# A change to a kernel

A Trainium2 kernel in raw Bass. Each change is traced through the code before it is run; then its result is given, and at the end why.

## The inputs

From the reference program:

~~~python
kernel_name = 'mk_macaron_d1_jaxref_r8_9a9d88'
~~~

The reference program's inputs, by name, type and shape:

~~~text
L0_attn_X: float32 [16, 256, 256]
L0_attn_Wq: float32 [256, 512]
L0_attn_Wk: float32 [256, 256]
L0_attn_Wv: float32 [256, 256]
L0_attn_Wo: float32 [512, 256]
L0_ffn_w_norm: float32 [256]
L0_ffn_w_router: float32 [256, 32]
L0_ffn_w_gate: float32 [32, 256, 176]
L0_ffn_w_up: float32 [32, 256, 176]
L0_ffn_w_down: float32 [32, 176, 256]
L0_ffn_sw_gate: float32 [256, 704]
L0_ffn_sw_up: float32 [256, 704]
L0_ffn_sw_down: float32 [704, 256]
L0_ffn_w_shared_gate: float32 [256, 1]
~~~

## The kernel

This version passes the check below. Parts that the changes do not touch are left out, as marked.

~~~python
from contextlib import ExitStack
import numpy as np
import concourse.bass as bass
from concourse import mybir
ACT = mybir.ActivationFunctionType
ALU = mybir.AluOpType
AX = mybir.AxisListType
F32 = mybir.dt.float32
F32R = mybir.dt.float32r
BF16 = mybir.dt.bfloat16
I32 = mybir.dt.int32
U32 = mybir.dt.uint32
NT = 32
NB = 8
D = 256
E = 32
F = 176
FS = 704
ROW = 264
TRASH = 4096
WEC = 1216
WSC = 1408
COST = {}
LATENCY = {"pe": 0.2, "act": 0.14, "dve": 0.13, "pool": 0.07, "to pe": 0.06, "to act": 0.0, "to dve": 0.0, "to pool": 0.02}
TABLES = {"silu": "silu", "es": "silu", "ex": "exp", "exp": "exp"}
OFF = {}
EARLY = (4, 4)
PRI = (10.0, 20.0, 60.0, 30.0, 15.0, 50.0, 52.0, 70.0)
class Queue:
    def __init__(self, name, sem, plan):
        self.name, self.sem, self.plan = name, sem, plan
        self.items, self.count, self.seen, self.clock, self.ready, self.table = [], 0, {}, 0.0, [], None
    def wait(self, keys):
        for key in keys:
            sem, value = self.plan.tokens[key]
            if self.seen.get(sem, 0) < value:
                self.items.append((sem, value))
                self.seen[sem] = value
    def put(self, build, sem, step, done, wait):
        self.items.append((build, sem, step))
    def __call__(self, builds, wait=(), done=None):
        self.wait(wait)
        builds = builds if isinstance(builds, list) else [builds]
        for build in builds[:-1]:
            self.put(build, None, 0, done, wait)
        self.plan.advance(self, wait, done)
        if done is None:
            self.put(builds[-1], None, 0, done, wait)
        else:
            self.count += 1
            self.plan.finish(done, self.sem, self.count, self.clock + LATENCY[self.name])
            self.put(builds[-1], self.sem, 1, done, wait)
    def dma(self, build, wait, done, slot):
        self.wait(wait)
        slot[1] += 16
        self.plan.finish(done, slot[0], slot[1], self.plan.transfer(self, wait, done))
        self.put(build, slot[0], 16, done, wait)
    def when(self, builds, wait, done=None, pri=None):
        self.plan.step(self, lambda: self(builds, wait, done), wait, pri)
    def or_(self, other):
        def when(builds, wait, done=None, pri=None):
            step = lambda: self.plan.chosen(builds, wait, done)
            self.plan.step((self, other), step, wait, pri)
        return when
    def dma_when(self, build, wait, done, slot, pri=None):
        self.plan.step(self, lambda: self.dma(build, wait, done, slot), wait, pri)
    def emit(self, engine):
        for item in self.items:
            if len(item) == 2:
                engine.wait_ge(*item)
            else:
                build, sem, step = item
                ins = build(engine)
                if sem is not None:
                    ins.then_inc(sem, step)
def label(key):
    while isinstance(key, tuple):
        key = key[0]
    return key
class Plan:
    def __init__(self):
        self.tokens, self.time, self.held, self.blocked, self.lanes, self.fresh = {}, {}, {}, {}, {}, []
        self.queues, self.n, self.left, self.pri, self.now, self.bus = [], 0, 0, 50.0, 0.0, 0.0
    def advance(self, queue, wait, done):
        start = max([queue.clock, self.now] + [self.time[k] + LATENCY["to " + queue.name] for k in wait])
        name = label(done)
        table = TABLES.get(name) if queue.name == "act" else None
        if table and table != queue.table:
            queue.table, start = table, start + 1.3
        queue.clock = start + (COST.get((queue.name, name), 0.5) if done is not None else 0.0)
    def transfer(self, queue, wait, done):
        start = max([queue.clock, self.now] + [self.time[k] for k in wait])
        if queue.name == "pool":
            queue.clock = start + 1.04
            return start + 3.2
        queue.clock = start + 0.48
        self.bus = max(self.bus, start + 1.13) + COST.get(("dma", label(done)), 1.0)
        return self.bus + 0.95
    def finish(self, key, sem, value, time):
        if key in self.tokens and key not in self.fresh:
            raise ValueError(f"{key} ends twice")
        self.tokens[key], self.time[key] = (sem, value), time
        self.fresh.append(key)
    def take(self, res):
        keys = self.held.get(res, [])
        if keys is None:
            raise ValueError(f"{res} is still in use at {self.now}")
        self.held[res] = None
        return keys
    def give(self, res, *keys):
        self.held[res] = list(keys)
    def free_at(self, res):
        keys = self.held.get(res, [])
        if keys is None or any(k not in self.time for k in keys):
            return None
        return max([self.time[k] for k in keys], default=0.0)
    def pick(self, *options):
        return min((t, n) for n, t in enumerate(self.free_at(o) for o in options) if t is not None)[1]
    def step(self, queue, fn, needs=(), pri=None, lane=None):
        self.n += 1
        self.left += 1
        queues = queue if isinstance(queue, tuple) else (queue,)
        s = (self.pri if pri is None else pri, self.n, queues, fn, list(needs), lane)
        if lane is not None:
            waiting = self.lanes.setdefault(lane, [])
            waiting.append(s)
            if len(waiting) > 1:
                return
        self.activate(s)
    def activate(self, s):
        for need in s[4]:
            if need[0] not in ("free", "any") and need not in self.tokens:
                self.blocked.setdefault(need, []).append(s)
                return
        for q in s[2]:
            q.ready.append(s)
# ... lines 137 to 150 left out
    def run(self):
        while self.left:
# ... lines 153 to 161 left out
            if best is None:
                waits = [(q.name, s[3].__qualname__.split(".")[-1], n[1:]) for q in self.queues for s in q.ready
                         for n in s[4] if n[0] in ("free", "any")]
                raise ValueError(f"{self.left} steps wait for each other: {waits}, {[k for k in self.blocked]}")
# ... lines 166 to 180 left out
def macaron_kernel(nc, X, ws, wsd, we, wr, wnorm, wqkv, wo, ident_d, iota_d, iotae_d, tri_d, cols_d,
                   sel_d, cs_d, out):
    top = ExitStack()
    bank = top.enter_context(nc.psum_tensor("banks", [128, 8, 512], F32))
    sem = lambda name: top.enter_context(nc.semaphore(name))
    plan = Plan()
    T, take, give = plan.tokens, plan.take, plan.give
    DS = {}
    PE, DVE, ACTQ, POOL, SP = plan.queues = [Queue(n, sem("done_" + n), plan) for n in
                                             ("pe", "dve", "act", "pool", "sp")]
    def slot(name):
        if name not in DS:
            DS[name] = [sem("dma_" + name), 0]
        return DS[name]
    def on(queue, *needs, pri=None, lane=None):
        return lambda fn: plan.step(queue, fn, needs, pri, lane)
    free = lambda *name: ("free", name)
    a_bank = lambda n, *banks: ("any", n, [("bank", b) for b in banks])
    def pick_bank(*banks):
        b = banks[plan.pick(*[("bank", b) for b in banks])]
        return b, take(("bank", b))
    dram = lambda name, shape: nc.dram_tensor("d_" + name, shape, F32, kind="Internal").ap()
    NF = 2
    rows_d = [dram(f"rows{f}", [TRASH + 128, ROW]) for f in range(NF)]
    acc_d = [dram(f"acc{f}", [TRASH + 128, D]) for f in range(NF)]
    ht_d = [dram(f"ht{f}", [NB, 128, 2 * 512]) for f in range(NF)]
# ... lines 207 to 212 left out
        def __init__(self, base):
            self.base = self.at = base
        def __call__(self, name, shape, dt=F32):
            size = int(np.prod(shape[1:])) * (2 if dt == BF16 else 4)
            t = nc.alloc_sbuf_tensor_at(name, shape, dt, offset=self.at)
            self.at += (size + 31) // 32 * 32
            return t
# ... lines 220 to 223 left out
    tri = sb("tri", [128, 128], BF16)
# ... lines 225 to 233 left out
    hf = sb("hf", [128, 2, 512])
    hh = [sb("hh0", [128, 2, 512], F32R)]
    hl = [sb("hl0", [128, 2, 512], F32R)]
# ... lines 237 to 246 left out
    xt = [sb(f"xt{i}", [128, 4, D]) for i in range(2)]
    rw = [sb(f"rw{i}", [128, 4, ROW]) for i in range(2)]
    htf = [sb(f"htf{i}", [128, 2, 512]) for i in range(2)]
    st = sb("st", [128, 4, 6])
# ... lines 251 to 254 left out
    sc = [sb(f"sc{i}", [128, 4, 4]) for i in range(3)]
# ... lines 256 to 282 left out
    zero = Region(sb.at)("zero", [128, ROW])
# ... lines 284 to 337 left out
    stage = sb("stage", [128, 2 * WSC + 6 * D])
    stagec = [sb(f"stagec{i}", [128, 128]) for i in range(2)]
    xt.append(sb("xt2", [128, 4, D]))
    rw.append(sb("rw2", [128, 4, ROW]))
    htf.append(sb("htf2", [128, 2, 512]))
    assert sb.at <= nc.sbuf_usable_end
    astage = Region(base_g)("astage", [128, 3072])
    def load(key, dst, src, name, wait=(), pri=0.0):
        SP.dma_when(lambda e: e.dma_start(dst, src), list(wait), key, slot(name), pri)
    def constants():
        def small():
            for dst, src in [(ident, ident_d), (stagec[0], iota_d), (iotae, iotae_d), (stagec[1], tri_d), (cols, cols_d)]:
                SP.dma(lambda e, dst=dst, src=src: e.dma_start(dst[:, :], src), [], "const", slot("const"))
            SP.dma(lambda e: e.dma_start(wrt[:, :, :].rearrange("p c n -> p (c n)"), wr), [], "const", slot("const"))
            SP.dma(lambda e: e.dma_start(wnb[:, :], wnorm.partition_broadcast(128)), [], "const", slot("const"))
        plan.step(SP, small, [], 0.1)
        DVE.when(lambda e: e.memset(zero[:, :], 0.0), [], "zero", 0.0)
        DVE.when(lambda e: e.memset(ones[:, :], 1.0), [], "ones", 0.0)
        DVE.when([lambda e: e.tensor_copy(iota[:, :], stagec[0][:, :]),
                  lambda e: e.tensor_copy(tri[:, :], stagec[1][:, :])], ["const"], "tri", 1.0)
        S2 = stage[:, 0:2 * WSC].rearrange("p (c n) -> p c n", c=2)
        W2 = ws.rearrange("p (c n) -> p c n", c=2)
        for n, (lo, hi) in enumerate(((0, 512), (512, 1024), (1024, WSC))):
            load(("ws", n), S2[:, :, lo:hi], W2[:, :, lo:hi], f"ws{n}", (), (0.12, 0.2, 0.4)[n])
            ACTQ.when(lambda e, lo=lo, hi=hi: e.activation(wsh[:, :, lo:hi], S2[:, :, lo:hi], ACT.Copy), [("ws", n)],
                      ("wsh", n), 1.0)
            DVE.when(lambda e, lo=lo, hi=hi: e.tensor_tensor(wsl[:, :, lo:hi], S2[:, :, lo:hi], wsh[:, :, lo:hi],
                                                             op=ALU.subtract), [("wsh", n)], ("wsl", n), 20.0)
        D2 = stage[:, 2 * WSC:].rearrange("p (c n) -> p c n", c=6)
        E2 = wsd.rearrange("p (c n) -> p c n", c=6)
        load("wsd", D2, E2, "wsd", (), 0.3)
        for n in range(2):
            c = slice(3 * n, 3 * n + 3)
            ACTQ.when(lambda e, c=c: e.activation(wdh[:, c, :], D2[:, c, :], ACT.Copy), ["wsd"], ("wdh", n), 1.0)
            DVE.when(lambda e, c=c: e.tensor_tensor(wdl[:, c, :], D2[:, c, :], wdh[:, c, :], op=ALU.subtract),
                     [("wdh", n)], ("wdl", n), 20.0)
    def zero_rows(key, dst, n, width):
        src = zero[:, 0:width].unsqueeze(1).to_broadcast([128, n, width])
        SP.dma_when(lambda e: e.dma_start(dst.rearrange("(t p) d -> p t d", p=128), src), ["zero"], key, slot(key), 40.0)
    def rows4(dram_, b):
        return dram_[512 * b:512 * b + 512, :].rearrange("(j p) d -> p j d", p=128)
    def rows2(dram_, n):
        return dram_[256 * n:256 * n + 256, :].rearrange("(j p) d -> p j d", p=128)
    def rsqrt_steps(k, a_, y_, t_, last=None, wait=()):
        ai, yi = a_.bitcast(I32), y_.bitcast(I32)
        DVE.when(lambda e: e.tensor_scalar(yi, ai, 1, None, op0=ALU.logical_shift_right), [k("var")], k("yi"))
        DVE.when(lambda e: e.tensor_scalar(yi, yi, -1, 0x5F3759DF, op0=ALU.mult, op1=ALU.add), [k("yi")], k("y0"))
        for it in range(3):
            y = k(f"y{it}")
            o, w, d = (last or y_, list(wait), k("rstd")) if it == 2 else (y_, [], k(f"y{it + 1}"))
            DVE.when(lambda e: e.tensor_tensor(t_, y_, y_, op=ALU.mult), [y], k(f"sq{it}"))
            DVE.when(lambda e: e.scalar_tensor_tensor(t_, t_, -0.5, a_, op0=ALU.mult, op1=ALU.mult), [k(f"sq{it}")],
                     k(f"sh{it}"))
            DVE.when(lambda e, o=o: e.scalar_tensor_tensor(o, t_, 1.5, y_, op0=ALU.add, op1=ALU.mult),
                     [k(f"sh{it}")] + w, d)
    spare = DVE.or_(POOL)
    def pre(f, b, x_dram, pri):
        i = b % len(xt)
        X_, W_, H_, S_ = xt[i], rw[i], htf[i], sc[i]
        k = lambda name: (name, f, b)
        fr = lambda *name: ("free", name + (f,))
        taken = lambda *name: take(name + (f,))
        given = lambda name, *keys: give(name + (f,), *keys)
        stage_ = lambda queue, name, *needs: on(queue, *needs, pri=pri, lane=(name, f))
        ready = [] if f == 0 else [("x2d", 2 * b), ("x2d", 2 * b + 1)]
        @on(SP, fr("xt", i), *ready, pri=pri if f or b > 1 else (-1.0, 0.15)[b], lane=("load_x", f))
        def load_x():
            SP.dma(lambda e: e.dma_start(X_[:, :, :], rows4(x_dram, b)), taken("xt", i) + ready, k("x"),
                   slot(f"x{i}"))
        @stage_(DVE, "stats", k("x"), fr("stat"))
        def stats():
            DVE([lambda e, j=j: e.bn_stats(st[:, j, :], X_[:, j, :]) for j in range(4)], [k("x")] + taken("stat"),
                k("st"))
            DVE.when([lambda e, j=j: e.bn_aggr(mv[:, j, :], st[:, j, :]) for j in range(4)], [k("st")], k("mv"))
            DVE.when([lambda e: e.tensor_scalar(a8[:, 0, :], mv[:, :, 1], 1e-5, None, op0=ALU.add),
                      lambda e: e.tensor_scalar(a8[:, 1, :], mv[:, :, 1], 1.0 + 1e-6, 1e-11, op0=ALU.mult,
                                                op1=ALU.add)], [k("mv")], k("var"))
            rsqrt_steps(k, a8[:, :, :], y8[:, :, :], t8[:, :, :])
        @stage_(DVE, "coefficients", fr("sc", i), fr("rw", i), k("rstd"))
        def coefficients():
            w, w_rw = taken("sc", i), taken("rw", i)
            DVE([lambda e: e.tensor_tensor(t8[:, :, :], y8[:, :, :], mv[:, :, 0].unsqueeze(1).to_broadcast([128, 2, 4]),
                                           op=ALU.mult),
                 lambda e: e.tensor_copy(S_[:, 0, :], y8[:, 1, :]),
                 lambda e: e.tensor_scalar(S_[:, 2, :], y8[:, 0, :], 0.5, 1.0, op0=ALU.mult, op1=ALU.add)],
                [k("rstd")] + w, k("mr"))
            DVE.when([lambda e: e.tensor_scalar(S_[:, 1, :], t8[:, 1, :], -1.0, None, op0=ALU.mult),
                      lambda e: e.tensor_scalar(S_[:, 3, :], t8[:, 0, :], -0.5, None, op0=ALU.mult)], [k("mr")],
                     k("sc"))
            given(("stat",), k("sc"))
            for j in range(4):
                scale = POOL.or_(DVE) if b == 0 else POOL.when
                scale(lambda e, j=j: e.tensor_scalar(W_[:, j, 0:D], X_[:, j, :], S_[:, 0, j:j + 1],
                                                     S_[:, 1, j:j + 1], op0=ALU.mult, op1=ALU.add),
                      [k("sc")] + w_rw, k(("hn", j)), pri)
                scale(lambda e, j=j: e.tensor_tensor(W_[:, j, 0:D], W_[:, j, 0:D], wnb[:, :], op=ALU.mult),
                      [k(("hn", j)), "const"], k(("h", j)), pri)
            for j in range(4):
                POOL.when(lambda e, j=j: e.tensor_scalar(X_[:, j, :], X_[:, j, :], S_[:, 2, j:j + 1],
                                                         S_[:, 3, j:j + 1], op0=ALU.mult, op1=ALU.add),
                          [k(("hn", j))], k(("res", j)), pri + 0.5)
            res = [k(("res", j)) for j in range(4)]
            given(("sc", i), *res)
            SP.dma_when(lambda e: e.dma_start(rows4(acc_d[f], b), X_[:, :, :]), res, k("acc"), slot(f"res{i}"))
            given(("xt", i), k("acc"), k("mv"))
        @stage_(PE, "features", fr("htf", i), a_bank(2, 5, 6, 7), *[k(("h", j)) for j in range(4)])
        def features():
            w = taken("htf", i)
            for c in range(2):
                bk, wb = pick_bank(5, 6, 7)
                PE([lambda e, c=c, j=j, bk=bk: e.transpose(bank[:, bk, 128 * j:128 * j + 128],
                                                           W_[:, j, 128 * c:128 * c + 128], ident[:, :])
                    for j in range(4)], [k(("h", j)) for j in range(4)] + wb + ["const"], k(("hT", c)))
                ACTQ.when(lambda e, c=c, bk=bk: e.activation(H_[:, c, :], bank[:, bk, :], ACT.Copy),
                          [k(("hT", c))] + w, k(("htf", c)))
                give(("bank", bk), k(("htf", c)))
            if b:
                SP.dma_when(lambda e: e.dma_start(ht_d[f][b], H_[:, :, :].rearrange("p c n -> p (c n)")),
                            [k(("htf", 0)), k(("htf", 1))], k("ht"), slot(f"ht{i}"))
        over = lambda x: x.unsqueeze(2).to_broadcast([128, 4, 32])
        @stage_(PE, "router", a_bank(1, 5, 6, 7), fr("lg"), k(("htf", 0)), k(("htf", 1)))
        def router():
            (bk, w), wl_ = pick_bank(5, 6, 7), taken("lg")
            PE([lambda e, c=c, q=64 * (j % 2), m=128 * (j // 2), j=j: e.matmul(
                bank[q:q + 64, bk, m:m + 128], wrt[:, c, :], H_[:, c, 128 * j:128 * j + 128],
                start=(c == 0), stop=(c == 1)) for j0 in (0, 2) for c in range(2) for j in (j0, j0 + 1)],
               [k(("htf", 0)), k(("htf", 1))] + w, k("lgT"))
            given(("htf", i), k("lgT"), *([k("ht")] if b else [("hl", f, 0, 0), ("hl", f, 0, 1)]))
            ACTQ.when(lambda e: e.activation(lg[:, :], bank[:, bk, 0:256], ACT.Copy), [k("lgT")] + wl_, k("lg"))
            give(("bank", bk), k("lg"))
        @stage_(PE, "logits", a_bank(1, 5, 6, 7), fr("pr"), fr("rs"), k("lg"))
        def logits():
            (bk, w), wr_, wp = pick_bank(5, 6, 7), taken("rs"), taken("pr")
            L4 = bank[:, bk, 0:256].rearrange("p (j n) -> p j n", j=4)
            LE = L4[:, :, 0:32]
            PE([lambda e, h=h: e.transpose(bank[:, bk, 128 * h:128 * h + 128], lg[:, 128 * h:128 * h + 128],
                                           ident[:, :]) for h in range(2)], [k("lg")] + w, k("lgt"))
            given(("lg",), k("lgt"))
            DVE.when(lambda e: e.tensor_reduce(mx[:, :], LE, axis=AX.X, op=ALU.max), [k("lgt")] + wp, k("mx"))
            DVE.when(lambda e: e.tensor_tensor(pr[:, :, :], LE, over(mx[:, :]), op=ALU.subtract), [k("mx")], k("ls"))
            ACTQ.when([lambda e: e.activation(rs[:, :], L4[:, :, 32], ACT.Tanh, scale=0.5),
                       lambda e: e.activation(pr[:, :, :], pr[:, :, :], ACT.Exp)], [k("ls")] + wr_, k("ex"))
            give(("bank", bk), k("ex"))
        @stage_(DVE, "softmax", fr("oh"), fr("mk"), free("sg", b), k("ex"))
        def softmax():
            woh, wmk = taken("oh"), taken("mk")
            DVE(lambda e: e.tensor_reduce(mx[:, :], pr[:, :, :], axis=AX.X, op=ALU.add), [k("ex")], k("sum"))
            DVE(lambda e: e.tensor_scalar(sg[:, 4 * b:4 * b + 4], rs[:, :], 0.25, 0.25, op0=ALU.mult, op1=ALU.add),
                [k("ex")] + take(("sg", b)), k("sg"))
            given(("rs",), k("sg"))
            DVE.when(lambda e: e.reciprocal(mx[:, :], mx[:, :]), [k("sum")], k("rec"))
            DVE.when(lambda e: e.tensor_tensor(pr[:, :, :], pr[:, :, :], over(mx[:, :]), op=ALU.mult), [k("rec")],
# ... lines 490 to 540 left out
        before = [("list", f, b - 1)] if b else []
# ... lines 542 to 555 left out
    def slot_numbers(f, pri):
        ready = ["tri"] if f == 0 else [("xa", 15)]
        frees = [] if f == 0 else [("ax", 0), ("ax", 1)]
        @on(ACTQ, *ready, *[("free", x) for x in frees], pri=pri)
        def _():
            ACTQ(lambda e: e.activation(iota16[:, :, :], iota[:, :].unsqueeze(2).to_broadcast([128, 128, 16]), ACT.Copy),
                 ready + [key for x in frees for key in take(x)], ("iota16", f))
    def indices(f, pri):
        k = lambda name: (name, f)
        @on(DVE, ("list", f, NB - 1), free("idx", f), pri=pri)
        def _():
            DVE([lambda e: e.tensor_scalar(ixa[:, :], lst[:, 0, :], 0.0, cols[:, 1:2], op0=ALU.is_equal, op1=ALU.mult),
                 lambda e: e.scalar_tensor_tensor(ixb[:, :], lst[:, 1, :], 128.0, lst[:, 0, :], op0=ALU.mult,
                                                  op1=ALU.add)], [("list", f, NB - 1)] + take(("idx", f)), k("ixb"))
            DVE.when(lambda e: e.scalar_tensor_tensor(idx[:, :], ixb[:, :], -1.0, ixa[:, :], op0=ALU.add,
                                                      op1=ALU.add), [k("ixb")], k("idx"))
    kind = {(f, b): "early" for f in range(NF) for b in range(EARLY[f])}
    def shared(f, sink, pri, quick):
        one = lambda fn, *a: (lambda: fn(*a))
        wah, w3 = {}, {}
        def products(b, p, col, name, cont):
            n, w = pick_bank(0, 1, 2)
            i, piece = b % 2, min(p // 2, 2)
            PE([lambda e, wt=wt, x=x, c=c, m=m: e.matmul(
                bank[:, n, :], wt[:, c, col:col + 128], x[i][:, c, :], start=(m == 0), stop=(m == 5))
                for m, (wt, x, c) in enumerate([(wt, x, c) for wt, x in ((wsh, hh), (wsl, hh), (wsh, hl))
                                                for c in range(2)])],
               [("hl", f, b, 0), ("hl", f, b, 1), ("wsl", piece)] + w, (name, f, b, p))
            if cont:
                give(("hh", f, i), (name, f, b, p))
            return n
        def gate(b, p):
            i = p % 2
            k = lambda name: (name, f, b, p)
            S_ = sa[i]
# ... lines 591 to 600 left out
        def up(b, p):
            finish_pair(b, p, products(b, p, 256 * p + 128, "up", False))
# ... lines 603 to 652 left out
        def fetch_sum(b, j):
            t = 4 * b + j
            ready = ("acc", f, b) if kind[f, b] == "early" else ("adds", f)
            @on(SP, ("free", ("av", f, j)), ready, pri=pri - 20.0)
            def _():
                SP.dma(lambda e: e.dma_start(av[j][:, :], acc_d[f][128 * t:128 * t + 128, :]),
                       [ready] + take(("av", f, j)), ("av", f, t), slot(f"av{j}"))
                give(("av", f, j), ("so", f, t))
        def evacuate(b, j):
# ... lines 662 to 664 left out
            if (f, b) in kind:
                DVE.when(lambda e: e.scalar_tensor_tensor(so[j][:, :], o, sg[:, t:t + 1], av[j][:, :], op0=ALU.mult,
                                                          op1=ALU.add), w + [("av", f, t)], ("so", f, t), quick)
            else:
                ACTQ.when(lambda e: e.activation(so[j][:, :], o, ACT.Copy, scale=sg[:, t:t + 1]), w, ("so", f, t),
                          quick)
            if j % 2:
                give(("bank", 3 + j // 2), ("so", f, t - 1), ("so", f, t))
            if j == 3:
                give(("sg", b), *[("so", f, 4 * b + x) for x in range(4)])
            where = {"early": acc_d[f], "late": sink}.get(kind.get((f, b)), sh_d[f])
            dst = where[128 * t:128 * t + 128, :]
            SP.dma_when(lambda e: e.dma_start(dst, so[j][:, :]), [("so", f, t)], ("sh", f, t), slot(f"so{j}"))
            give(("so", f, j), ("sh", f, t))
        def prep(b):
            i = b % 2
            w = take(("hh", f, i))
            for c in range(2):
                src, ready = (hf, ("hf", f, b)) if b else (htf[0], (("htf", c), f, b))
                ACTQ.when(lambda e, c=c, src=src: e.activation(hh[i][:, c, :], src[:, c, :], ACT.Copy), [ready] + w,
                          ("hh", f, b, c), quick)
                (spare if b else DVE.when)(
                    lambda e, c=c, src=src: e.tensor_tensor(hl[i][:, c, :], src[:, c, :], hh[i][:, c, :],
                                                            op=ALU.subtract), [("hh", f, b, c)], ("hl", f, b, c),
                    quick)
            if b:
                SP.dma(lambda e: e.dma_start(hf[:, :, :].rearrange("p c n -> p (c n)"), ht_d[f][b]),
                       [("ht", f, b)] + take(("hf",)), ("hf", f, b), slot("hf"))
                give(("hf",), ("hl", f, b, 0), ("hl", f, b, 1))
        def add_down(b, p):
            needs = [("al", f, b, p), ("wdl", p // 3)]
            if p == 0:
                needs += [free("bank", 3), free("bank", 4)]
            if p == 5:
                needs += [free("so", f, j) for j in range(4)]
            plan.step(PE, one(down, b, p), needs, pri, ("shared", f))
        todo = [(b, p) for b in range(NB) for p in range(6)]
        for b in range(NB):
            plan.step(SP, one(prep, b), [free("hh", f, b % 2)] + ([("ht", f, b), free("hf")] if b else []), pri - 30.0, ("prep", f))
        for n, (b, p) in enumerate(todo):
            common = [("hl", f, b, 0), ("hl", f, b, 1), a_bank(1, 0, 1, 2)]
            plan.step(PE, one(gate, b, p), common + [("wsl", min(p // 2, 2)), free("sa", p % 2), free("ah", f, n % 3)], pri, ("shared", f))
            if p < 5:
                plan.step(PE, one(up, b, p), common, pri, ("shared", f))
            if n >= 2:
                add_down(*todo[n - 2])
        for bp in todo[-2:]:
            add_down(*bp)
    def experts(f, pri):
        PART = ((0, 704), (704, WEC))
        def expert(e):
            i, g, y = e % 2, e % 3, e % 4
            k = lambda name: (name, f, e)
            fr = lambda *name: ("free", name + (f,))
            taken = lambda *name: take(name + (f,))
            given = lambda name, *keys: give(name + (f,), *keys)
            stage_ = lambda queue, name, *needs: on(queue, *needs, pri=pri + 0.1 * e, lane=(name, f))
            def weights(n):
                lo, hi = PART[n]
                @stage_(SP, f"fetch_w{n}", fr("wf", i, n), *([("list", f, NB // 2)] if e < 2 else []))
                def fetch_w():
                    SP.dma(lambda q: q.dma_start(wf[i][:, lo:hi], we[e][:, lo:hi]), taken("wf", i, n), k(f"wf{n}"),
                           slot(f"wf{i}_{n}"))
                @stage_(ACTQ, f"split_w{n}", fr("wh", i, n), k(f"wf{n}"))
                def split_w():
                    ACTQ(lambda q: q.activation(wh[i][:, lo:hi], wf[i][:, lo:hi], ACT.Copy),
                         [k(f"wf{n}")] + taken("wh", i, n), k(f"wh{n}"))
                    spare(lambda q: q.tensor_tensor(wl[i][:, lo:hi], wf[i][:, lo:hi], wh[i][:, lo:hi],
                                                    op=ALU.subtract), [k(f"wh{n}")], k(f"wl{n}"))
                    given(("wf", i, n), k(f"wl{n}"))
# ... lines 735 to 738 left out
            def fetch_g():
                POOL.dma(lambda q: q.indirect_dma_start(gr[g][:, :], None, rows_d[f],
                                                        bass.IndirectOffsetOnAxis(ap=idx[:, e:e + 1], axis=0)),
                         [("idx", f)] + deps + taken("gr", g), k("gr"), slot(f"gr{g}"))
            @stage_(PE, "rows_T", a_bank(1, 5, 6, 7), k("gr"), fr("gh", i))
            def rows_T():
                (bk, w), wg = pick_bank(5, 6, 7), taken("gh", i)
                PE([lambda q, c=c: q.transpose(bank[:, bk, 128 * c:128 * c + 128], gr[g][:, 128 * c:128 * c + 128],
                                               ident[:, :]) for c in range(2)], [k("gr")] + w, k("gT"))
                ACTQ.when(lambda q: q.activation(gh[i][:, :], bank[:, bk, 0:256], ACT.Copy), [k("gT")] + wg, k("gh"))
                DVE.when(lambda q: q.tensor_tensor(gl[i][:, :], bank[:, bk, 0:256], gh[i][:, :], op=ALU.subtract),
                         [k("gh")], k("gl"))
                give(("bank", bk), k("gl"))
            @stage_(DVE, "weight", k("gr"), fr("w1", y), fr("w4", i))
            def weight():
                ww = taken("w1", y) + taken("w4", i)
                DVE(lambda q: q.scalar_tensor_tensor(w4[i][:, :], gr[g][:, 256:260], float(e), gr[g][:, 260:264],
                                                     op0=ALU.is_equal, op1=ALU.mult), [k("gr")] + ww, k("w4"))
                DVE.when(lambda q: q.tensor_reduce(w1[y][:, :], w4[i][:, :], axis=AX.X, op=ALU.add), [k("w4")],
                         k("w1"))
                given(("w4", i), k("w1"))
                given(("gr", g), k("w4"), k("gT"))
# ... lines 761 to 790 left out
            def down():
# ... lines 792 to 802 left out
                given(("w1", y), k("ye"))
            wait = [k("ye")] + ([("add", f, e - 1)] if e else [("acc", f, b) for b in range(NB)] + [f"z_acc{f}"]
                                + [("sh", f, t) for t in range(4 * EARLY[f])])
            @stage_(POOL, "scatter", *wait)
            def scatter():
                POOL.dma(lambda q: q.indirect_dma_start(
                    acc_d[f], bass.IndirectOffsetOnAxis(ap=idx[:, e:e + 1], axis=0), ye[y][:, :], None,
                    compute_op=ALU.add), wait, ("adds", f) if e == E - 1 else k("add"), slot("add"))
                given(("ye", y), ("adds", f) if e == E - 1 else k("add"))
        for i in range(2):
            @on(DVE, free("eh", i, f), pri=pri - 1.0)
            def _(i=i):
                DVE(lambda q: q.memset(eh[i][32:64, 128:256].bitcast(F32), 0.0), take(("eh", i, f)), ("gap", f, i))
                give(("eh", i, f), ("gap", f, i))
        for e in range(E):
            expert(e)
    def combine(f, b, sink, pri):
        i = b % len(xt)
        A_, B_ = xt[i], htf[i]
# ... lines 822 to 824 left out
        def _():
# ... lines 826 to 831 left out
            SP.dma(lambda e: e.dma_start(B4, rows4(sh_d[f], b)), [("sh", f, 4 * b + j) for j in range(4)]
                   + take(("htf", i, f)), ("cb", f, b), slot(f"cb{i}"))
            SP.dma(lambda e: e.dma_start(A_[:, :, :], rows4(acc_d[f], b)), [("adds", f)] + take(("xt", i, f)),
                   ("ca", f, b), slot(f"ca{i}"))
            DVE.when(lambda e: e.tensor_tensor(A_[:, :, :], A_[:, :, :], B4, op=ALU.add), [("ca", f, b), ("cb", f, b)],
                     ("tot", f, b))
            give(("htf", i, f), ("tot", f, b))
            SP.dma_when(lambda e: e.dma_start(rows4(sink, b), A_[:, :, :]), [("tot", f, b)], ("out", f, b),
                        slot(f"ca{i}"))
            give(("xt", i, f), ("out", f, b))
    SCALE = 1.0 / (16.0 * 50.0)
    def split_weights(name, key, lo, hi, h_, l_, wait, pri):
        hv, lv = (x[:, :, :].rearrange("p c n -> p (c n)") for x in (h_, l_))
        ACTQ.when(lambda e: e.activation(hv, astage[:, lo:hi], ACT.Copy), [name] + wait, key + "h", pri)
        DVE.when(lambda e: e.tensor_tensor(lv, astage[:, lo:hi], hv, op=ALU.subtract), [key + "h"], key + "l", pri)
    def attention_constants():
        load("wqkv", astage[:, 0:2048], wqkv, "wqkv", [("wsl", n) for n in range(3)] + [("wdl", n) for n in range(2)]
             + ["tri"], 40.0)
        load("wo", astage[:, 2048:3072], wo, "wo", ["wqkv"], 40.0)
        load("cs", cs[:, :, :].rearrange("p c n -> p (c n)"), cs_d, "cs", ["wo"], 40.0)
        load("sel", selw[:, :, :].rearrange("p c n -> p (c n)"), sel_d, "sel", ["wo"], 40.0)
        split_weights("wo", "wo2", 2048, 3072, woh, wol, [], 40.0)
        DVE.when(lambda e: e.tensor_copy(selr[:, :, :], selw[:, :, :]), ["sel"], "selr", 40.0)
        DVE.when(lambda e: e.memset(onec[:, :, :], 0.0), [], "onec0", 40.0)
        DVE.when([lambda e, g=g: e.memset(onec[:, g, g:g + 1], 1.0) for g in range(2)], ["onec0"], "onec", 40.0)
        split_weights("wqkv", "wq", 0, 2048, wqh, wql,
                      [("list", 0, NB - 1)] + [(x, 0, b) for x in ("rows", "acc") for b in range(NB)]
                      + [("ht", 0, b) for b in range(1, NB)] + [("hl", 0, 0, 0), ("hl", 0, 0, 1)],
                      15.0)
    def attention(pri0):
        own = {}
        any_of = lambda name, n: ("any", 1, [(name, i) for i in range(n)])
        pick = lambda name, n: plan.pick(*[(name, i) for i in range(n)])
        def batch(n, pri):
            i = n % 2
            k = lambda name: (name, n)
            fr = lambda *names: [("free", x) for x in names]
            stage_ = lambda queue, name, *needs, p=0.0: on(queue, *needs, pri=pri + p + OFF.get(name, 0.0), lane=(name,))
            M_ = nm2[i]
            @stage_(SP, "fetch", any_of("xa", len(xa)), free("ax", i), ("adds", 0), ("sh", 0, 2 * n), ("sh", 0, 2 * n + 1))
            def fetch():
                ix = own["xa", n] = pick("xa", len(xa))
                X_ = xa[ix]
                src = acc_d[0] if kind.get((0, n // 2)) == "early" else sh_d[0]
                SP.dma(lambda e: e.dma_start(X_[:, :, :], rows2(src, n)),
                       [("sh", 0, 2 * n), ("sh", 0, 2 * n + 1), ("adds", 0)] + take(("xa", ix)), k("xa"),
                       slot(f"xa{ix}"))
                if (0, n // 2) in kind:
                    plan.finish(k("xs"), *T[k("xa")], plan.time[k("xa")])
                    return
                SP.dma(lambda e: e.dma_start(ax[i][:, :, :], rows2(acc_d[0], n)),
                       [("adds", 0)] + take(("ax", i)), k("ax"), slot(f"ax{i}"))
                POOL.when(lambda e: e.tensor_tensor(X_[:, :, :], X_[:, :, :], ax[i][:, :, :], op=ALU.add),
# ... lines 885 to 887 left out
            def norm():
                w = take(("hn",)) + take(("astat",))
                X_ = xa[own["xa", n]]
                @on(DVE, k("xs"))
                def _():
                    DVE([lambda e, j=j: e.bn_stats(ast[:, j, :], X_[:, j, :]) for j in range(2)], [k("xs")] + w,
                        k("ast"))
# ... lines 895 to 906 left out
            @stage_(PE, "hT", any_of("ht", len(hts)), a_bank(1, 5, 6, 7), k("hn"))
            def hT():
                bk, w = pick_bank(5, 6, 7)
                it = own["ht", n] = pick("ht", len(hts))
# ... lines 911 to 917 left out
                DVE.when(lambda e: e.tensor_tensor(htl[:, :, :], o, hth[:, :, :], op=ALU.subtract), [k("hh")], k("hl"))
                give(("bank", bk), k("hl"))
                give(("ht", it), k("vp"), *[("qp", n, u) for u in range(3)])
            PASS = [(0, 0), (1, 0), (0, 1)]
            W_ = (wqh, wql)
            SIX = [(m, a, b, c) for m, (a, b, c) in enumerate([(a, b, c) for a, b in PASS for c in range(2)])]
            @stage_(PE, "value", a_bank(1, 5, 6, 7), any_of("vv", len(vv)), k("hl"), "wql", p=0.03)
            def value():
                bk, wb = pick_bank(5, 6, 7)
                iv = own["vv", n] = pick("vv", len(vv))
                wv, X3 = take(("vv", iv)), hts[own["ht", n]]
                PE([lambda e, t=t, m=m, a=a, b=b, c=c: e.matmul(
                    bank[:, bk, 256 * t:256 * t + 256], X3[b][:, c, 128 * t:128 * t + 128],
                    W_[a][:, c, 768:1024], start=(m == 0), stop=(m == 5)) for t in range(2) for m, a, b, c in SIX],
                   [k("hl"), "wql"] + wb, k("vp"))
                ACTQ.when(lambda e: e.activation(vv[iv][:, :, :], bank[:, bk, :].rearrange("p (t n) -> p t n", t=2),
                                                 ACT.Copy), [k("vp")] + wv, k("v"))
                give(("bank", bk), k("v"))
            def unit(u):
                k = lambda name: (name, n, u)
                @stage_(PE, "unit", a_bank(1, 5, 6, 7), ("hl", n), "wql", p=0.01)
                def _():
# ... lines 940 to 944 left out
                    P_ = bank[:, bk, :].rearrange("p (h n) -> p h n", h=2)
                    cos, sin = cs[:, 0, :], cs[:, 1, :]
                    @on(DVE, free("t2"), any_of("t1", 2), k("qp"), "cs")
                    def _():
# ... lines 949 to 960 left out
                        def _():
                            iq = pick("qhl", len(qhl))
                            Q_ = qhl[iq]
                            DVE(lambda e: e.tensor_copy(Q_[:, 0, :, :], T1[:, :, :]), [k("rot")] + take(("qhl", iq)),
                                k("qh"))
                            DVE.when(lambda e: e.tensor_tensor(Q_[:, 1, :, :], T1[:, :, :], Q_[:, 0, :, :],
                                                               op=ALU.subtract), [k("qh")], k("ql"))
                            dst = qk_d[i][u].rearrange("(l h p n) -> p l h n", l=2, h=2, p=128)
                            SP.dma_when(lambda e: e.dma_start(dst, Q_[:, :, :, :].bitcast(F32)),
                                        [k("ql")] + take(("qk", i, u)), k("qk"), slot(f"qk{iq}"))
                            give(("qhl", iq), k("qk"))
# ... lines 972 to 981 left out
                def stack():
                    w = take((name, j))
                    for lo, hi, a, b in parts:
                        SP.dma(lambda e, lo=lo, hi=hi, a=a, b=b: e.dma_start(
                            dst[lo:hi, :, :].rearrange("p h n -> p (h n)").bitcast(F32), src[a:b, :]),
                            [("qk", n, u)] + w, ("stk", n, u), slot(f"{name}{j}"))
                    give(("qk", i, u), ("stk", n, u))
            for u in (2, 0, 1):
                unit(u)
            def head_pair(m):
# ... lines 992 to 1037 left out
                def pv():
                    iv = own["vv", n]
                    V_ = vv[iv]
# ... lines 1041 to 1077 left out
            def sums_out():
                w = take(("smd", i))
                for g in range(2):
                    SP.dma(lambda e, g=g: e.dma_start(sm_d[i][g], sm[g:128:32, :]), [("sm", n)] + w, ("smd", n),
                           slot("smd"))
                give(("sm",), ("smd", n))
            @stage_(SP, "sums_in", ("smd", n), free("rc", i), p=-1.0)
            def sums_in():
                SP.dma(lambda e: e.dma_start(rc[i][:, :], sm_d[i].rearrange("g j (a b) -> (g j a) b", b=32)),
                       [("smd", n)] + take(("rc", i)), ("rcl", n), slot(f"rcl{i}"))
                give(("smd", i), ("rcl", n))
            @stage_(DVE, "recip", ("rcl", n), free("rhl", i), p=-1.0)
            def recip():
                w = take(("rhl", i))
                DVE(lambda e: e.reciprocal(rc[i][:, :], rc[i][:, :]), [("rcl", n)], ("rc", n))
                DVE.when(lambda e: e.tensor_copy(rhl[i][:, 0, :], rc[i][:, :]), [("rc", n)] + w, ("rh", n))
                DVE.when(lambda e: e.tensor_tensor(rhl[i][:, 1, :], rc[i][:, :], rhl[i][:, 0, :], op=ALU.subtract),
                         [("rh", n)], ("rl", n))
                give(("rc", i), ("rl", n))
            @stage_(SP, "recip_out", ("rl", n), free("rcd", i), p=-1.0)
            def recip_out():
                SP.dma(lambda e: e.dma_start(rc_d[i].rearrange("l (p b) -> p l b", p=128),
                                             rhl[i][:, :, :].bitcast(F32)), [("rl", n)] + take(("rcd", i)),
                       ("rcd", n), slot(f"rcd{i}"))
                give(("rhl", i), ("rcd", n))
            @stage_(SP, "recip_in", ("rcd", n), free("rcb"), p=-1.0)
            def recip_in():
                SP.dma(lambda e: e.dma_start(rcb[:, :].bitcast(F32), rc_d[i].rearrange("l (r q) -> (l r) q", q=512)),
                       [("rcd", n)] + take(("rcb",)), ("rcb", n), slot("rcb"))
                give(("rcd", i), ("rcb", n))
                give(("rcb",), ("bc", n, 1))
            def scale_y(g):
                k = lambda name: (name, n, g)
                Y_ = yu[i][g]
                @stage_(PE, "scale_y", ("rcb", n), ("yu", n, g), "selr", a_bank(1, 5, 6, 7), free("yh", g), p=-1.0)
                def _():
                    (bk, w), wh_ = pick_bank(5, 6, 7), take(("yh", g))
                    PE(lambda e: e.matmul(bank[:, bk, :], selr[:, g, :], rcb[:, :], start=True, stop=True),
                       [("rcb", n), "selr"] + w, k("bc"))
                    DVE.when(lambda e: e.tensor_tensor(Y_[:, :], Y_[:, :], bank[:, bk, :], op=ALU.mult),
                             [k("bc"), k("yu")], k("yn"))
                    give(("bank", bk), k("yn"))
                    ACTQ.when(lambda e: e.activation(yh[g][:, :], Y_[:, :], ACT.Copy), [k("yn")] + wh_, k("yh"))
                    DVE.when(lambda e: e.tensor_tensor(yl[g][:, :], Y_[:, :], yh[g][:, :], op=ALU.subtract),
                             [k("yh")], k("yl"))
                    give(("yu", i, g), k("yl"))
# ... lines 1124 to 1126 left out
            def project():
# ... lines 1128 to 1130 left out
                X_ = xa[ix]
# ... lines 1132 to 1149 left out
    def reserve(names, *keys):
        for name in names:
            give(name, *keys)
# ... lines 1153 to 1192 left out
        def _(e):
            PE.emit(e)
        @block.vector
        def _(e):
            DVE.emit(e)
        @block.scalar
        def _(e):
            ACTQ.emit(e)
        @block.gpsimd
        def _(e):
            POOL.emit(e)
        @block.sync
        def _(e):
            SP.emit(e)
            for s, value in DS.values():
                e.wait_ge(s, value)
# ... lines 1209 to 1238 left out
    tri = (p[:, None] < p[None, :]).astype(f32)
# ... lines 1240 to 1253 left out
_OUTS = [((16, 256, 256), "float32")]
def kernel(**inputs):
# ... lines 1256 to 1259 left out
    for name, a in layouts(inputs).items():
        a = np.ascontiguousarray(a)
        arrays[f"in_{name}_dram"] = a
        args.append(nc.dram_tensor(f"in_{name}_dram", a.shape, mybir.dt.from_np(a.dtype), kind="ExternalInput").ap())
    o = nc.dram_tensor("out_0_dram", (4096, D), F32, kind="ExternalOutput").ap()
# ... lines 1265 to 1268 left out
~~~

## The check

Each version is built for the chip and then run in the instruction-level simulator with its race detector on. The run must end, and the outputs must be finite and agree with the reference within bounds. A version can fail by a data race, a semaphore race, a deadlock, NaN or inf, wrong values, a read of memory that it has not written, or a refusal by the build. The simulator fills memory that was never written with NaN and refuses most reads of bytes that still belong to an earlier tile. The race detector takes semaphore waits and drains, with what follows from them, as order. Queue order serves between TensorE's matmuls and transposes, except in the row-tile case below; on another engine it does not order a compute instruction's write after an earlier compute instruction's read, whatever the distance. It also counts as data races, when nothing orders them, two engines on one PSUM bank and 32-partition quadrant, reads included; two matmuls from different row tiles of one tiling mode into one bank and quadrant; and two Pool instructions in which different Q7 cores both read or both write the same 16 partitions, the cores being counted from each operand's start partition. A wait on an engine's compute instruction covers its earlier compute instructions. Most reads of SBUF or PSUM bytes last written under another tensor's name are refused, padding included.

## Change 1, to the kernel above

~~~diff
--- before.py
+++ after.py
@@ -402,12 +402,22 @@
         ready = [] if f == 0 else [("x2d", 2 * b), ("x2d", 2 * b + 1)]
         @on(SP, fr("xt", i), *ready, pri=pri if f or b > 1 else (-1.0, 0.15)[b], lane=("load_x", f))
         def load_x():
-            SP.dma(lambda e: e.dma_start(X_[:, :, :], rows4(x_dram, b)), taken("xt", i) + ready, k("x"),
-                   slot(f"x{i}"))
-        @stage_(DVE, "stats", k("x"), fr("stat"))
+            w = taken("xt", i) + ready
+            if f == 0 and b == 0:
+                for h in range(2):
+                    SP.dma(lambda e, h=h: e.dma_start(X_[:, 2 * h:2 * h + 2, :], rows2(x_dram, h)), w, k(f"x{h}"),
+                           slot(f"xh{h}"))
+            else:
+                SP.dma(lambda e: e.dma_start(X_[:, :, :], rows4(x_dram, b)), w, k("x0"), slot(f"x{i}"))
+        @stage_(DVE, "stats", k("x0"), fr("stat"))
         def stats():
-            DVE([lambda e, j=j: e.bn_stats(st[:, j, :], X_[:, j, :]) for j in range(4)], [k("x")] + taken("stat"),
-                k("st"))
+            bn = [lambda e, j=j: e.bn_stats(st[:, j, :], X_[:, j, :]) for j in range(4)]
+            w = [k("x0")] + taken("stat")
+            if f == 0 and b == 0:
+                DVE(bn[0:2], w)
+                DVE.when(bn[2:4], [k("x1")], k("st"))
+            else:
+                DVE(bn, w, k("st"))
             DVE.when([lambda e, j=j: e.bn_aggr(mv[:, j, :], st[:, j, :]) for j in range(4)], [k("st")], k("mv"))
             DVE.when([lambda e: e.tensor_scalar(a8[:, 0, :], mv[:, :, 1], 1e-5, None, op0=ALU.add),
                       lambda e: e.tensor_scalar(a8[:, 1, :], mv[:, :, 1], 1.0 + 1e-6, 1e-11, op0=ALU.mult,
@@ -451,6 +461,15 @@
                 ACTQ.when(lambda e, c=c, bk=bk: e.activation(H_[:, c, :], bank[:, bk, :], ACT.Copy),
                           [k(("hT", c))] + w, k(("htf", c)))
                 give(("bank", bk), k(("htf", c)))
+                if b == 0:
+                    if c == 0:
+                        wh0 = take(("hh", f, 0))
+                    ACTQ.when(lambda e, c=c, bk=bk: e.activation(hh[0][:, c, :], bank[:, bk, :], ACT.Copy),
+                              [k(("hT", c))] + wh0, ("hh", f, 0, c), pri - 1.0)
+                    DVE.when(lambda e, c=c, bk=bk: e.tensor_tensor(hl[0][:, c, :], bank[:, bk, :], hh[0][:, c, :],
+                                                                   op=ALU.subtract), [("hh", f, 0, c)],
+                             ("hl", f, 0, c), pri - 1.0)
+                    give(("bank", bk), k(("htf", c)), ("hl", f, 0, c))
             if b:
                 SP.dma_when(lambda e: e.dma_start(ht_d[f][b], H_[:, :, :].rearrange("p c n -> p (c n)")),
                             [k(("htf", 0)), k(("htf", 1))], k("ht"), slot(f"ht{i}"))
@@ -462,7 +481,7 @@
                 bank[q:q + 64, bk, m:m + 128], wrt[:, c, :], H_[:, c, 128 * j:128 * j + 128],
                 start=(c == 0), stop=(c == 1)) for j0 in (0, 2) for c in range(2) for j in (j0, j0 + 1)],
                [k(("htf", 0)), k(("htf", 1))] + w, k("lgT"))
-            given(("htf", i), k("lgT"), *([k("ht")] if b else [("hl", f, 0, 0), ("hl", f, 0, 1)]))
+            given(("htf", i), k("lgT"), *([k("ht")] if b else []))
             ACTQ.when(lambda e: e.activation(lg[:, :], bank[:, bk, 0:256], ACT.Copy), [k("lgT")] + wl_, k("lg"))
             give(("bank", bk), k("lg"))
         @stage_(PE, "logits", a_bank(1, 5, 6, 7), fr("pr"), fr("rs"), k("lg"))
@@ -678,19 +697,15 @@
             give(("so", f, j), ("sh", f, t))
         def prep(b):
             i = b % 2
+            SP.dma(lambda e: e.dma_start(hf[:, :, :].rearrange("p c n -> p (c n)"), ht_d[f][b]),
+                   [("ht", f, b)] + take(("hf",)), ("hf", f, b), slot("hf"))
             w = take(("hh", f, i))
             for c in range(2):
-                src, ready = (hf, ("hf", f, b)) if b else (htf[0], (("htf", c), f, b))
-                ACTQ.when(lambda e, c=c, src=src: e.activation(hh[i][:, c, :], src[:, c, :], ACT.Copy), [ready] + w,
+                ACTQ.when(lambda e, c=c: e.activation(hh[i][:, c, :], hf[:, c, :], ACT.Copy), [("hf", f, b)] + w,
                           ("hh", f, b, c), quick)
-                (spare if b else DVE.when)(
-                    lambda e, c=c, src=src: e.tensor_tensor(hl[i][:, c, :], src[:, c, :], hh[i][:, c, :],
-                                                            op=ALU.subtract), [("hh", f, b, c)], ("hl", f, b, c),
-                    quick)
-            if b:
-                SP.dma(lambda e: e.dma_start(hf[:, :, :].rearrange("p c n -> p (c n)"), ht_d[f][b]),
-                       [("ht", f, b)] + take(("hf",)), ("hf", f, b), slot("hf"))
-                give(("hf",), ("hl", f, b, 0), ("hl", f, b, 1))
+                spare(lambda e, c=c: e.tensor_tensor(hl[i][:, c, :], hf[:, c, :], hh[i][:, c, :], op=ALU.subtract),
+                      [("hh", f, b, c)], ("hl", f, b, c), quick)
+            give(("hf",), ("hl", f, b, 0), ("hl", f, b, 1))
         def add_down(b, p):
             needs = [("al", f, b, p), ("wdl", p // 3)]
             if p == 0:
@@ -699,8 +714,8 @@
                 needs += [free("so", f, j) for j in range(4)]
             plan.step(PE, one(down, b, p), needs, pri, ("shared", f))
         todo = [(b, p) for b in range(NB) for p in range(6)]
-        for b in range(NB):
-            plan.step(SP, one(prep, b), [free("hh", f, b % 2)] + ([("ht", f, b), free("hf")] if b else []), pri - 30.0, ("prep", f))
+        for b in range(1, NB):
+            plan.step(SP, one(prep, b), [("ht", f, b), free("hf"), free("hh", f, b % 2)], pri - 30.0, ("prep", f))
         for n, (b, p) in enumerate(todo):
             common = [("hl", f, b, 0), ("hl", f, b, 1), a_bank(1, 0, 1, 2)]
             plan.step(PE, one(gate, b, p), common + [("wsl", min(p // 2, 2)), free("sa", p % 2), free("ah", f, n % 3)], pri, ("shared", f))
@@ -856,7 +871,7 @@
         DVE.when([lambda e, g=g: e.memset(onec[:, g, g:g + 1], 1.0) for g in range(2)], ["onec0"], "onec", 40.0)
         split_weights("wqkv", "wq", 0, 2048, wqh, wql,
                       [("list", 0, NB - 1)] + [(x, 0, b) for x in ("rows", "acc") for b in range(NB)]
-                      + [("ht", 0, b) for b in range(1, NB)] + [("hl", 0, 0, 0), ("hl", 0, 0, 1)],
+                      + [("ht", 0, b) for b in range(1, NB)],
                       15.0)
     def attention(pri0):
         own = {}
~~~

### Trace

1. Hunks in diff order.
- `load_x`: the `(0, 0)` load becomes two DMAs with keys `x0`, `x1` and slots `xh0`, `xh1`. Others use key `x0` and slot `x{i}`.
- `stats`: for `(0, 0)` the four `bn_stats` become two groups writing `st`.
- `features`: for `b == 0` there is a second ACT read of PSUM bank `bk` into `hh[0]`, a DVE read of `bk` into `hl[0]`, and a second `give` of the bank.
- `router`: the free list of `htf` loses the two `hl` keys.
- `prep`: the `b == 0` branch goes, and the `hf` load moves to the front.
- `shared`: the prep steps start at `b = 1`.
- `attention_constants`: the `wqkv` split loses the two `hl` keys.

2. The split load. `rows2(x_dram, h)` covers rows 256h to 256h+255 as `p j d` with two `j`. h=0 fills `X_[:, 0:2, :]` with rows 0–255 and h=1 fills `X_[:, 2:4, :]` with rows 256–511. `rows4(x_dram, 0)` put row 128j+p at `[p, j]`, so the placement is unchanged. Each half is 128 × 2 × 256 on both sides, so the shapes agree. Each slot carries one DMA and reaches 16, so no two in-flight DMAs share a semaphore. The final loop over `DS.values()` also waits for both.

3. Is `x1` waited for before every reader of `X_`? `DVE(bn[0:2], w)` has `done=None`: it waits for `x0` and increments nothing. `DVE.when(bn[2:4], [k("x1")], k("st"))` waits for `x1`, and its last instruction increments. A wait on `st` covers the earlier DVE instructions, including the first pair of `bn_stats`. The scale steps on Pool or DVE wait for `sc`, which follows `rstd`, `var`, `mv` and `st`, so both halves have landed by then. For other blocks (f=0, b=1 for example) key `x0` is the whole load. `advance` with `done=None` calls `label(None)`, which returns `None`, and adds no cost. Those two hunks hold on the printed lines.

4. Who owns `hh[0]` now? `wh0 = take(("hh", f, 0))` runs at c=0 of `features` and is reused at c=1. For f=0 nothing printed has given that resource earlier, so it takes an empty list and marks it in use. Could `prep(2)` take it first? `prep(1)` heads the lane ("prep", f) and needs `("ht", f, 1)`, which is produced in `features` of b=1. That step is behind b=0 in the lane ("features", f). So `prep(2)` comes after the take, and its `free("hh", f, 0)` needs the `give` in `products`. For f=1 `features` does not list `free("hh", 1, 0)`; the keys from the take enter `ACTQ.when`'s wait list, and `activate` blocks that step until they are in `tokens`. What `reserve` gives there is in left-out lines.

5. Operands. ACT reads PSUM fp32 and writes `hh[0]` in SBUF. DVE has one PSUM tensor, `bank[:, bk, :]`, and one SBUF tensor, `hh[0]`; the Trainium skill's PSUM page allows a VectorE instruction one tensor input from PSUM. The shapes are 128 × 512 throughout. `hl[0]` is written before gate(0, 0) reads it, since gate lists both `("hl", f, b, c)` keys. All legal.

6. Order inside bank `bk` for f=0, b=0, c=0. Say `pick_bank` gives 5. Four PE transposes fill bank 5 and finish as `hT`. Three readers follow:
- R1 on ACT: `H_[:, c, :]` from `bank[:, bk, :]`, waits `[k(("hT", c))] + w`, done `htf`, no `pri` argument.
- R2 on ACT: `hh[0]` from the same bank, waits `[k(("hT", c))] + wh0`, done `("hh", f, 0, c)`, `pri - 1.0`.
- R3 on DVE: `hl[0]` from the same bank, waits `[("hh", f, 0, c)]` only.
All three cover 128 partitions of one bank, that is, all four quadrants.

7. Is R3 ordered against R1? R3's only wait is on R2's ACT increment. If ACT issues R1 then R2, the wait on R2 covers R1 too. If ACT issues R2 then R1, R1 lies behind the awaited count and nothing orders it against R3: R1 waits for PE only. So the answer turns on which of the two ACT steps is chosen first.

8. Which is chosen? `PE(...)` has already put `hT` into `tokens`, so both steps pass `activate` when they are made and both enter `ACTQ.ready` inside the same `features` call. For f=0 `w` and `wh0` are empty as far as printed, so both become ready at the same modelled time. Their tuples begin with priority: R2 has `pri - 1.0`, while R1 has `self.pri`. The default of that is 50.0; if the left-out part of `run` sets it to the running step's priority, it is `pri`. Either way R2's number is the smaller. Smaller means earlier in the printed usage: the first load has -1.0, the early constants 0.0 to 1.0, and late fills 40.0. The selection code itself is left out, but with equal readiness the priority points to R2 before R1.

9. The resulting queues: ACT waits for `hT`, then R2 with +1, then R1 with +1. DVE waits for R2's count, then R3. R1 comes behind R2 on ACT while R3 runs on DVE, both reading bank 5 across all partitions. The skill's PSUM page has a ScalarE read with a VectorE read on one bank and quadrant raise `PSUM_COLLISION`, and the check counts two engines on one bank, reads included. The later `give(("bank", bk), k(("htf", c)), ("hl", f, 0, c))` lists both keys, so it protects the next user of the bank but puts no order between R1 and R3. c=1 repeats this in another bank, and f=1, b=0 may too.

10. Does something else chain them? The `router` step waits for `htf`, but R3 does not wait for the router. In `rows_T` and attention's `hT`, by contrast, the DVE subtract waits for the one ACT reader of the bank. No chain closes step 7.

11. Remaining hunks. `htf` freed without the `hl` keys: R3 no longer reads `htf`, so `lgT` (and `ht` when b > 0) covers its remaining printed readers. The same holds for the `wqkv` split. In `prep`, the `hf` load precedes the copies and `give(("hf",), ...)` carries both `hl` keys; `prep` now lists `ht`, `hf` and `hh` as needs for each b ≥ 1. These close.

12. Weighing. The split load, ownership and operands hold. The fault is R1 on ACT against R3 on DVE in one PSUM bank, unordered when R2 is put ahead of R1, which its smaller priority favours. Doubt remains because the selection loop is left out; were R1 chosen first, the version would probably be clean. The forecast is that the race detector reports a PSUM bank conflict in `features` of the first block.

Verdict before the run: it fails with a data race (chance of passing: 17 in 100).

### Result

The version failed with a data race.

~~~text
PsumBankConflict: PSUM bank conflict (core 0): Activation READ(banks) and the earlier DVE READ(banks) both use PSUM bank 5, partitions 0-31, and nothing orders them: the earlier instruction is DVE instruction #54 and engine Activation is only synchronized with DVE instructions through #45.
Prior Instruction I-7229 : DVE TensorTensor wait:S[done_act]>=7 out=[dt.float32r@hl0_64_set:[[1024, 128], [1, 512]]] in=[dt.float32@banks_set+2560:[[4096, 128], [1, 512]], dt.float32r@hh0_63_set:[[1024, 128], [1, 512]]] op=AluOpType.subtract  update:S[done_dve]++1
Current Instruction I-11302 : ACT Activation out=[dt.float32@htf0_87_set:[[1024, 128], [1, 512]]] in=[dt.float32@banks_set+2560:[[4096, 128], [1, 512]], 0, 1, 0] func=ActivationFunctionType.Copy  update:S[done_act]++1
~~~

## Trying a fix

Step 9 found it: I-7229 is R3 on DVE, waiting only for done_act>=7, and I-11302 is R1 on ACT, both reading bank 5. R3 must also wait for `k(("htf", c))`; this orders the engines whichever ACT copy is chosen first, for both chunks and both `f`.

~~~diff
--- before.py
+++ after.py
@@ -468,5 +468,5 @@
                               [k(("hT", c))] + wh0, ("hh", f, 0, c), pri - 1.0)
                     DVE.when(lambda e, c=c, bk=bk: e.tensor_tensor(hl[0][:, c, :], bank[:, bk, :], hh[0][:, c, :],
-                                                                   op=ALU.subtract), [("hh", f, 0, c)],
+                                                                   op=ALU.subtract), [("hh", f, 0, c), k(("htf", c))],
                              ("hl", f, 0, c), pri - 1.0)
                     give(("bank", bk), k(("htf", c)), ("hl", f, 0, c))
~~~

The subtract now starts after both ACT reads of its bank, in either ACT order, and the bank's next user still waits for `htf` and `hl`. Neither ACT copy waits for the subtract, so no cycle arises, and no buffer or semaphore is added. The remaining risk lies in the left-out selection and reservations: the second block's early use of `hh[0]`, or another race that the first report hid. Chance of passing: 85 in 100.

The patched version passed the check.

The run confirms that, with the extra wait, the simulator meets no conflict in either block and no second fault behind the first; the patched version was not run on a chip. The patch cures the fault: the subtract starts after both ACT reads of its bank. It gives up the subtract's possible overlap with the `htf` copy, which was the fault, and keeps every hunk of the change. The other hunks passed together, so none is proven alone.

## Why change 1 failed

Before the change each feature bank had one reader, the `htf` copy; the subtract read `htf[0]` in SBUF, so no second engine read the bank.

The rule comes from the message and the Trainium skill's PSUM page: ScalarE and VectorE reads of one bank and quadrant at once raise `PSUM_COLLISION`, and colliding reads mostly return wrong data. On a chip the two reads could overlap; not run.

The trace in hindsight. The forecast was right. Steps 7 and 8 decided it and hold: step 7 set the condition and step 8 settled it by priority. Step 8 rested on the left-out selection loop; the message removes that doubt, since the awaited ACT count excludes the `htf` copy. Step 4 left f=1's `hh` resource to left-out lines; the patched version's pass shows no fault there under the check, though `reserve`'s calls remain unseen. Step 6's example bank 5 matches the message.

To carry over. When a change adds a second engine's access to a PSUM bank and quadrant, check that it is ordered, in either direction, against every access that another engine makes there, reads included, and not only against the one producing its other operand. Of an engine's own compute instructions, a wait on it covers only those issued up to the counted instruction, so look at what decides the issue order, here the priorities.
